# Running the patch-statistics and input-scale stages of the tokenizer pipeline one tile further ahead on the vector and GpSimd engines

A Trainium2 kernel in raw Bass, reviewed for correctness before it was run.

## The reference

~~~python
import numpy as np
import jax
import jax.numpy as jnp
def _softmax(x, axis=-1):
    return jax.nn.softmax(x, axis=axis)
def _gelu(x):
    return jax.nn.gelu(x, approximate=True)
def _silu(x):
    return jax.nn.silu(x)
def _sigmoid(x):
    return jax.nn.sigmoid(x)
def _layernorm(x, axis=-1, eps=1e-05):
    m = jnp.mean(x, axis=axis, keepdims=True)
    v = jnp.var(x, axis=axis, keepdims=True)
    return (x - m) / jnp.sqrt(v + eps)
def _scatter_add(tgt, idx, src, axis=0):
    return tgt.at[idx].add(src)
def _segment_sum(src, seg, n):
    return jax.ops.segment_sum(src, seg, n)
kernel_name = 'mk_vit_tower_d1_tok_img1024_r4_202159'
def setup_inputs(seed: int=0):
    np.random.seed(seed)
    _w = jnp.asarray
    def _rec_inputs():
        import jax
        import jax.numpy as jnp
        _rk = jax.random.key(seed)
        x = -0.00016672 + 0.999947 * jax.random.normal(jax.random.fold_in(_rk, 1), (64, 3, 96, 96), jnp.float32)
        return x
    x = _rec_inputs()
    def _L0_tok_setup():
        import jax, jax.numpy as jnp
        import numpy as np
        B, C, H, W = (64, 3, 96, 96)
        P = 16
        NP = H // P * (W // P)
        PD = C * P * P
        ED = 256
        NCLS = 1
        def _layernorm(x, g, b, eps=1e-05):
            mu = jnp.mean(x, axis=-1, keepdims=True)
            var = jnp.mean(jnp.square(x - mu), axis=-1, keepdims=True)
            return (x - mu) * jax.lax.rsqrt(var + eps) * g + b
        key = jax.random.key(seed)
        ks = jax.random.split(key, 8)
        x = jax.random.normal(ks[0], (B, C, H, W), dtype=jnp.float32)
        ln1_g = jnp.ones((PD,), jnp.float32)
        ln1_b = jnp.zeros((PD,), jnp.float32)
        W_proj = jax.random.normal(ks[1], (PD, ED), jnp.float32) / np.sqrt(PD)
        b_proj = jnp.zeros((ED,), jnp.float32)
        ln2_g = jnp.ones((ED,), jnp.float32)
        ln2_b = jnp.zeros((ED,), jnp.float32)
        cls_token = jax.random.normal(ks[2], (1, NCLS, ED), jnp.float32)
        pos_emb = jax.random.normal(ks[3], (1, NP + NCLS, ED), jnp.float32)
        return {'x': x, 'ln1_g': ln1_g, 'ln1_b': ln1_b, 'W_proj': W_proj, 'b_proj': b_proj, 'ln2_g': ln2_g, 'ln2_b': ln2_b, 'cls_token': cls_token, 'pos_emb': pos_emb}
    _L0_tok_all = _L0_tok_setup()
    _L0_tok_in = {k: v for k, v in _L0_tok_all.items() if k in ('ln1_g', 'ln1_b', 'W_proj', 'b_proj', 'ln2_g', 'ln2_b', 'cls_token', 'pos_emb')}
    del _L0_tok_all
    def _L0_attn_setup():
        import jax, jax.numpy as jnp
        import numpy as np
        B, L, H = (8, 512, 256)
        MASK_IDENTITY = True
        key = jax.random.key(seed)
        ks = jax.random.split(key, 7)
        s = 1.0 / np.sqrt(H)
        return {'x': jax.random.normal(ks[0], (B, L, H), dtype=jnp.float32), 'Wq': jax.random.uniform(ks[1], (H, H), jnp.float32, -s, s), 'bq': jax.random.uniform(ks[2], (H,), jnp.float32, -s, s), 'Wk': jax.random.uniform(ks[3], (H, H), jnp.float32, -s, s), 'bk': jax.random.uniform(ks[4], (H,), jnp.float32, -s, s), 'Wv': jax.random.uniform(ks[5], (H, H), jnp.float32, -s, s), 'bv': jax.random.uniform(ks[6], (H,), jnp.float32, -s, s)}
    _L0_attn_all = _L0_attn_setup()
    _L0_attn_in = {k: v for k, v in _L0_attn_all.items() if k in ('Wq', 'bq', 'Wk', 'bk', 'Wv', 'bv')}
    del _L0_attn_all
    def _L0_ffn_setup():
        import jax, jax.numpy as jnp
        from jax import lax
        import numpy as np
        B, S, D, H, DO, E, K = (4, 512, 256, 1024, 256, 8, 2)
        CAP_FACTOR = 1.5
        LN_EPS = 1e-05
        key = jax.random.key(seed)
        ks = jax.random.split(key, 8)
        s_in = 1.0 / np.sqrt(D)
        s_h = 1.0 / np.sqrt(H)
        return {'x': jax.random.normal(ks[0], (B, S, D), dtype=jnp.float32), 'router_w': jax.random.normal(ks[1], (D, E), dtype=jnp.float32) * s_in, 'router_b': jnp.zeros((E,), dtype=jnp.float32), 'w1': jax.random.normal(ks[2], (E, D, H), dtype=jnp.float32) * s_in, 'b1': jnp.zeros((E, H), dtype=jnp.float32), 'w2': jax.random.normal(ks[3], (E, H, DO), dtype=jnp.float32) * s_h, 'b2': jnp.zeros((E, DO), dtype=jnp.float32), 'ln_g': jnp.ones((DO,), dtype=jnp.float32), 'ln_b': jnp.zeros((DO,), dtype=jnp.float32)}
    _L0_ffn_all = _L0_ffn_setup()
    _L0_ffn_in = {k: v for k, v in _L0_ffn_all.items() if k in ('router_w', 'router_b', 'w1', 'b1', 'w2', 'b2', 'ln_g', 'ln_b')}
    del _L0_ffn_all
    return {'x': x, 'L0_tok_ln1_g': _L0_tok_in['ln1_g'], 'L0_tok_ln1_b': _L0_tok_in['ln1_b'], 'L0_tok_W_proj': _L0_tok_in['W_proj'], 'L0_tok_b_proj': _L0_tok_in['b_proj'], 'L0_tok_ln2_g': _L0_tok_in['ln2_g'], 'L0_tok_ln2_b': _L0_tok_in['ln2_b'], 'L0_tok_cls_token': _L0_tok_in['cls_token'], 'L0_tok_pos_emb': _L0_tok_in['pos_emb'], 'L0_attn_Wq': _L0_attn_in['Wq'], 'L0_attn_bq': _L0_attn_in['bq'], 'L0_attn_Wk': _L0_attn_in['Wk'], 'L0_attn_bk': _L0_attn_in['bk'], 'L0_attn_Wv': _L0_attn_in['Wv'], 'L0_attn_bv': _L0_attn_in['bv'], 'L0_ffn_router_w': _L0_ffn_in['router_w'], 'L0_ffn_router_b': _L0_ffn_in['router_b'], 'L0_ffn_w1': _L0_ffn_in['w1'], 'L0_ffn_b1': _L0_ffn_in['b1'], 'L0_ffn_w2': _L0_ffn_in['w2'], 'L0_ffn_b2': _L0_ffn_in['b2'], 'L0_ffn_ln_g': _L0_ffn_in['ln_g'], 'L0_ffn_ln_b': _L0_ffn_in['ln_b']}
def reference(x, L0_tok_ln1_g, L0_tok_ln1_b, L0_tok_W_proj, L0_tok_b_proj, L0_tok_ln2_g, L0_tok_ln2_b, L0_tok_cls_token, L0_tok_pos_emb, L0_attn_Wq, L0_attn_bq, L0_attn_Wk, L0_attn_bk, L0_attn_Wv, L0_attn_bv, L0_ffn_router_w, L0_ffn_router_b, L0_ffn_w1, L0_ffn_b1, L0_ffn_w2, L0_ffn_b2, L0_ffn_ln_g, L0_ffn_ln_b):
    import jax
    import jax.numpy as jnp
    def _L0_tok_ref(x, ln1_g, ln1_b, W_proj, b_proj, ln2_g, ln2_b, cls_token, pos_emb):
        import jax, jax.numpy as jnp
        import numpy as np
        B, C, H, W = (64, 3, 96, 96)
        P = 16
        NP = H // P * (W // P)
        PD = C * P * P
        ED = 256
        NCLS = 1
        def _layernorm(x, g, b, eps=1e-05):
            mu = jnp.mean(x, axis=-1, keepdims=True)
            var = jnp.mean(jnp.square(x - mu), axis=-1, keepdims=True)
            return (x - mu) * jax.lax.rsqrt(var + eps) * g + b
        b = x.shape[0]
        h, w = (H // P, W // P)
        patches = x.reshape(b, C, h, P, w, P)
        patches = patches.transpose(0, 2, 4, 3, 5, 1).reshape(b, h * w, P * P * C)
        z = _layernorm(patches, ln1_g, ln1_b)
        z = jnp.einsum('bnp,pe->bne', z, W_proj) + b_proj
        z = _layernorm(z, ln2_g, ln2_b)
        cls = jnp.broadcast_to(cls_token, (b, NCLS, ED))
        z = jnp.concatenate([cls, z], axis=1)
        z = z + pos_emb
        return z
    def _L0_attn_ref(x, Wq, bq, Wk, bk, Wv, bv):
        import jax, jax.numpy as jnp
        import numpy as np
        B, L, H = (8, 512, 256)
        MASK_IDENTITY = True
        q = jnp.einsum('blh,oh->blo', x, Wq) + bq
        k = jnp.einsum('blh,oh->blo', x, Wk) + bk
        v = jnp.einsum('blh,oh->blo', x, Wv) + bv
        hidden = q.shape[-1]
        attn = jnp.einsum('blh,bmh->blm', q / hidden, k)
        if MASK_IDENTITY:
            mask_value = -jnp.finfo(attn.dtype).max
            eye = jnp.eye(attn.shape[-1], dtype=bool)
            attn = jnp.where(eye[None, :, :], mask_value, attn)
        attn = jax.nn.softmax(attn, axis=-1)
        return jnp.einsum('blm,bmh->blh', attn, v)
    def _L0_ffn_ref(x, router_w, router_b, w1, b1, w2, b2, ln_g, ln_b):
        import jax, jax.numpy as jnp
        from jax import lax
        import numpy as np
        B, S, D, H, DO, E, K = (4, 512, 256, 1024, 256, 8, 2)
        CAP_FACTOR = 1.5
        LN_EPS = 1e-05
        Bx, Sx, Dx = x.shape
        N = Bx * Sx
        capacity = max(int(N * CAP_FACTOR / E), K)
        logits = jnp.einsum('bsd,de->bse', x, router_w) + router_b
        probs = jax.nn.softmax(logits, axis=-1)
        topv, topi = lax.top_k(probs, K)
        topv = topv / topv.sum(axis=-1, keepdims=True)
        flat_i = topi.reshape(-1)
        flat_v = topv.reshape(-1)
        mask = flat_i[None, :] == jnp.arange(E)[:, None]
        prio = jnp.where(mask, flat_v[None, :], -1.0)
        pv, pp = lax.top_k(prio, capacity)
        valid = pv > 0.0
        tok = jnp.where(valid, pp // K, 0)
        w = jnp.where(valid, pv, 0.0)
        x_flat = x.reshape(N, Dx)
        xin = x_flat[tok]
        h = jax.nn.gelu(jnp.einsum('ecd,edh->ech', xin, w1) + b1[:, None, :], approximate=False)
        out_e = jnp.einsum('ech,eho->eco', h, w2) + b2[:, None, :]
        out_e = out_e * w[..., None]
        out = jnp.zeros((N, DO), dtype=x.dtype)
        out = out.at[tok.reshape(-1)].add(out_e.reshape(-1, DO))
        out = out.reshape(Bx, Sx, DO)
        mu = out.mean(axis=-1, keepdims=True)
        var = out.var(axis=-1, keepdims=True)
        out = (out - mu) / jnp.sqrt(var + LN_EPS) * ln_g + ln_b
        return out
    h = _L0_tok_ref(x, L0_tok_ln1_g, L0_tok_ln1_b, L0_tok_W_proj, L0_tok_b_proj, L0_tok_ln2_g, L0_tok_ln2_b, L0_tok_cls_token, L0_tok_pos_emb)
    h = h + _L0_attn_ref(_layernorm(h, axis=-1), L0_attn_Wq, L0_attn_bq, L0_attn_Wk, L0_attn_bk, L0_attn_Wv, L0_attn_bv)
    h = h + _L0_ffn_ref(_layernorm(h, axis=-1), L0_ffn_router_w, L0_ffn_router_b, L0_ffn_w1, L0_ffn_b1, L0_ffn_w2, L0_ffn_b2, L0_ffn_ln_g, L0_ffn_ln_b)
    return h
_drawn_inputs = setup_inputs
def setup_inputs(seed=0):
    import zlib
    import numpy as np
    out = dict(_drawn_inputs(seed))
    spreads = {'L0_tok_ln1_g': (1.0, 0.2),
     'L0_tok_ln1_b': (0.0, 0.1),
     'L0_tok_b_proj': (0.0, 0.1),
     'L0_tok_ln2_g': (1.0, 0.2),
     'L0_tok_ln2_b': (0.0, 0.1),
     'L0_ffn_router_b': (0.0, 0.1),
     'L0_ffn_b1': (0.0, 0.1),
     'L0_ffn_b2': (0.0, 0.1),
     'L0_ffn_ln_g': (1.0, 0.2),
     'L0_ffn_ln_b': (0.0, 0.1)}
    factors = {'L0_attn_bq': 24.774, 'L0_attn_bk': 64.0}
    for name, (base, spread) in spreads.items():
        noise = np.random.default_rng([zlib.crc32(name.encode()), seed]).standard_normal(out[name].shape)
        drawn = base * np.exp(spread * noise) if base else spread * noise
        out[name] = jnp.asarray(drawn.astype(out[name].dtype))
    for name, factor in factors.items():
        out[name] = (out[name] * factor).astype(out[name].dtype)
    return out
~~~

## The kernel before

This version passed the check below.

Parts that the change does not touch are left out, as marked.

~~~python
from contextlib import ExitStack
import concourse.bass as bass
from concourse import mybir
fp32 = mybir.dt.float32
fp32r = mybir.dt.float32r
bf16 = mybir.dt.bfloat16
i32 = mybir.dt.int32
u32 = mybir.dt.uint32
u16 = mybir.dt.uint16
ALU = mybir.AluOpType
ACT = mybir.ActivationFunctionType
AX = mybir.AxisListType
EPS = 1e-5
MASKED = -3.0e38
def rep(ap, dim, n):
    shape = list(ap.shape)
    shape[dim] = n
    return ap.broadcast_to(shape)
def vit_tower(nc, x, ln1_g, ln1_b, w_proj, b_proj, ln2_g, ln2_b, cls_token, pos_emb,
              wq_t, bq, wk_t, bk, wv_t, bv, router_w, router_b, w1, b1, w2, b2, ln_g, ln_b, out):
    IMAGES, PATCHES, PD = x.shape
    ED = w_proj.shape[1]
    L = PATCHES + 1
    PER = 128 // L
    P = 112
    TILES = -(-IMAGES // PER)
    LIVE_LAST = (IMAGES - PER * (TILES - 1)) * L
    PC = PD // 128
    EC = ED // 128
    E, _, HID = w1.shape
    HC = HID // 128
    CAP = int(IMAGES * L * 1.5 / E)
    JT = -(-CAP // P)
    SLOTS = JT * P
    COLS = E * JT
    PAD = 24
    Q = 2 * TILES
    HALF = PD // 2
    TRASH = Q * P
    WAYS = 16
    SHIFTS = [12, 8, 4, 0]
    ctx = ExitStack()
    with ctx:
        def sb(name, shape, dt=fp32):
            return ctx.enter_context(nc.sbuf_tensor(name, shape, dt))
        def sem(name):
            return ctx.enter_context(nc.semaphore(name))
        x2_rows = nc.dram_tensor("x2_rows", [TILES * P, ED], fp32, kind="Internal").ap()
        y_rows = nc.dram_tensor("y_rows", [TRASH + COLS * P, ED], fp32, kind="Internal").ap()
# ... lines 50 to 89 left out
        ZT = 14
        FILLS = -(-Q // ZT)
        zero = scratch
        GATES = PAD * P
# ... lines 94 to 123 left out
        H = sb("H", [P, TILES, ED])
        LG = sb("LG", [P, E, TILES])
# ... lines 126 to 137 left out
        V = sb("V", [P, E, PAD])
# ... lines 139 to 180 left out
        WS = EC * HID
# ... lines 182 to 200 left out
        pz = ctx.enter_context(nc.psum_tensor("pz", [128, 2, 512], fp32))
        pall = ctx.enter_context(nc.psum_tensor("pall", [128, 6, 512], fp32))
# ... lines 203 to 208 left out
        x_in = [sem("x_in0"), sem("x_in1")]
        x_st = sem("x_st"); x_mv = sem("x_mv"); x_rs0 = sem("x_rs0"); x_rs = sem("x_rs"); x_nb = sem("x_nb"); x_n = sem("x_n")
        xT_ps = sem("xT_ps"); xT_sb = sem("xT_sb"); z_ps = sem("z_ps"); xT_lo = sem("xT_lo"); wp_hi = sem("wp_hi"); c_zb = sem("c_zb")
        z_st = sem("z_st"); z_mv = sem("z_mv"); z_rs0 = sem("z_rs0"); z_rs = sem("z_rs"); z_n = sem("z_n")
# ... lines 213 to 252 left out
        N_W, N_G, N_A, N_L = 16 * 4, 16 * 4 * PER, 16 * 8, 16 * 4
        SKEW = 5
        STEPS = TILES + SKEW
        def pipeline(eng, step, lo_, hi_, first=0):
            assert (hi_ - lo_) % 2 == 0
            for i in range(first, lo_):
                step(i, i % 2)
            with eng.Fori(0, (hi_ - lo_) // 2) as j:
                i = j * 2 + lo_
                step(i, lo_ % 2)
                step(i + 1, (lo_ + 1) % 2)
            for i in range(hi_, STEPS):
                step(i, i % 2)
        def at(t):
            return t if isinstance(t, int) else bass.ds(t, 1)
# ... lines 268 to 278 left out
        def _(sp):
# ... lines 280 to 298 left out
            load_x(1, 1)
            def step(i, par):
                t = i + 2
                if live(t):
                    need(sp, x_n, i + 1)
                    load_x(t, par)
                t = i - 4
# ... lines 306 to 316 left out
                if isinstance(i, int) and 0 <= i - 2 < FILLS:
# ... lines 318 to 320 left out
                    sp.dma_start(yz[:, a:b, :], zero[:, 0:(b - a) * ED].rearrange("p (q f) -> p q f", f=ED))\
                        .then_inc(s_fill, 16)
            pipeline(sp, step, 7, 19)
            def load_w1(e):
                src = w1[e:e + 1] if isinstance(e, int) else w1[bass.ds(e, 1)]
                sp.dma_start(w1r[:, :, :], src.rearrange("a (c p) h -> p (a c) h", p=128)).then_inc(w1_in, 16)
            def load_w2(e):
                src = w2[e:e + 1] if isinstance(e, int) else w2[bass.ds(e, 1)]
                sp.dma_start(w2r[:, :, :], src.rearrange("a (k p) o -> p (a k) o", p=128)).then_inc(w2_in, 16)
            sp.wait_ge(x_n, TILES)
            sp.wait_ge(xT_ps, TILES)
            sp.wait_ge(z_ps, TILES)
# ... lines 333 to 343 left out
            PAIRS = TILES // 2
# ... lines 345 to 380 left out
        def _(act):
# ... lines 382 to 389 left out
            def norm_x(t, par):
                need(act, x_nb, t + 1)
                need(act, xT_ps, t - 1)
                nc.scalar.activation(xn[:, par, :], xin[:, par, :], ACT.Identity, bias=rs[:, 0, 2:3],
                                     scale=rs[:, 0, 1:2]).then_inc(x_n, 1)
            act.wait_ge(c_w, N_W)
            for c in range(PC):
# ... lines 397 to 406 left out
            norm_x(0, 0)
            def step(i, par):
                t = i - 3
                if live(t):
# ... lines 411 to 444 left out
                if live(t):
                    need(act, x2T_ps, t + 1)
                    need(act, l_ps, t)
                    nc.scalar.copy(x2T[:, :], bank(4)[:, 0:EC * P]).then_inc(x2T_sb, 1)
            pipeline(act, step, 6, 20)
            act.wait_ge(r_dl, 1)
            nc.scalar.activation(ed[:, :], dl[:, :], ACT.Exp).then_inc(r_ed, 1)
# ... lines 452 to 527 left out
        def _(pe):
# ... lines 529 to 533 left out
            nc.tensor.matmul(bank(2)[0:2, 0:ED], onesrow[0:1, 0:2], bproj[0:1, :], start=False, stop=True)\
                .then_inc(c_pe, 1)
            def step(i, par):
                odd = (par + 1) % 2
                t = i
                if live(t):
                    need(pe, x_n, t + 1)
                    need(pe, xT_lo, t)
                    for c in range(PC):
# ... lines 543 to 591 left out
                if live(t):
# ... lines 593 to 595 left out
                    need(pe, g_h, t)
                    nc.tensor.matmul(bank(7)[0:P, 0:ED], probT[:, :], v[:, odd, :], start=True, stop=True)\
                        .then_inc(o_ps, 1)
                t = i - 2
# ... lines 600 to 607 left out
                if live(t):
                    need(pe, x1_ok, t + 1)
                    need(pe, x1T_sb, t)
                    for c in range(EC):
                        m = nc.tensor.transpose(bank(6)[:, c * P:(c + 1) * P],
                                                x1[:, odd, c * 128:(c + 1) * 128], ident[0:P, 0:P])
                    m.then_inc(x1T_ps, 1)
                t = i - 4
                if live(t):
# ... lines 617 to 622 left out
                    m.then_inc(x2T_ps, 1)
            pipeline(pe, step, 6, 22)
            pe.wait_ge(l_sb, TILES)
            pe.wait_ge(g_h, TILES)
# ... lines 627 to 644 left out
            pe.wait_ge(r_val, 2)
            for q in range(Q):
                if q % 4 == 0:
                    pe.wait_ge(r_lo, q // 4 + 1)
                m = nc.tensor.matmul(bank(4)[0:P, 0:2 * COLS], ohlo[:, q, :],
                                     ohval[:, q, :, :].rearrange("p a b -> p (a b)"),
                                     start=(q == 0), stop=(q == Q - 1))
            m.then_inc(r_list, 1)
            def transposes(e, par):
                pe.wait_ge(x_lo, e) if not isinstance(e, int) else need(pe, x_lo, e)
                for j in range(JT):
                    pe.wait_ge(g_in[par][j], e_count(e, par, 16))
                    for c in range(EC):
                        m = nc.tensor.transpose(bank(4 + c)[:, j * P:(j + 1) * P],
                                                xg[:, par, j, c * 128:(c + 1) * 128], ident[0:P, 0:P])
                m.then_inc(gT_ps, 1)
            def expert(e, par, last=False):
                pe.wait_ge(w1_lo, e + 1)
                pe.wait_ge(x_lo, e + 1)
                for k in range(HC):
                    need(pe, u_sb, e * HC + k - 3)
                    n = 0
                    for c in range(EC):
                        for w, xs in ((w1h, xgh), (w1h, xgl), (w1l, xgh)):
                            m = nc.tensor.matmul(bank(k % 4)[:, 0:SLOTS], w[:, c, k * 128:(k + 1) * 128], xs[:, c, :],
                                                 start=(n == 0), stop=(n == 3 * EC - 1))
                            n += 1
                    m.then_inc(u_ps, 1)
                if not last:
                    transposes(e + 1, 1 - par)
                for j in range(JT):
                    need(pe, y_sb, e * JT + j - 1)
                    n = 0
                    for k in range(HC):
                        if j == 0:
                            if k % (HC // 2) == 0:
                                pe.wait_ge(w2_lo, e * 2 + 1 + 2 * k // HC)
                            pe.wait_ge(h_lo, e * HC + k + 1)
                        for hs, w in ((hh, w2h), (hh, w2l), (hl, w2h)):
                            m = nc.tensor.matmul(bank(6 + j % 2)[0:P, 0:ED], hs[:, k, j * P:(j + 1) * P], w[:, k, :],
                                                 start=(n == 0), stop=(n == 3 * HC - 1))
                            n += 1
                    m.then_inc(y_ps, 1)
            transposes(0, 0)
            expert(0, 0)
            expert(1, 1)
            with pe.Fori(0, (E - 4) // 2) as j:
                for par in range(2):
                    expert(j * 2 + 2 + par, par)
            expert(E - 2, 0)
            expert(E - 1, 1, last=True)
        @block.vector
        def _(dve):
            V_ = nc.vector
            V_.memset(xin[:, :, :], 0.0).then_inc(s_xz, 1)
            V_.memset(g2m[:, :], 0.0)
            V_.memset(posb[:, :], 0.0)
            V_.memset(posadd[:, :], 0.0).then_inc(s_zero, 1)
            V_.memset(V[:, :, :], 0.0)
            dve.wait_ge(c_w, N_W)
            dve.wait_ge(c_pool, 1)
            V_.tensor_copy(ln1bb[:, :, :], rep(ln1b[:, :].rearrange("p (c a) -> p c a", a=1), 2, 2)).then_inc(c_dve, 1)
            def stats_x(t, par):
                three = 48
                if isinstance(t, int):
                    n = sum(min(PER, IMAGES - PER * s) for s in range(par, t + 1, 2))
                    dve.wait_ge(x_in[par], 16 * n)
                else:
                    dve.wait_ge(x_in[par], (t - par + 2) * (three // 2))
                for hlf in range(2):
                    m = V_.bn_stats(xstat[:, hlf, :], xin[:, par, hlf * HALF:(hlf + 1) * HALF])
                m.then_inc(x_st, 1)
                plain(dve, (x_st, t + 1), (x_nb, t))
                V_.bn_aggr(xmv[:, :], xstat[:, :, :].rearrange("p a b -> p (a b)")).then_inc(x_mv, 1)
            stats_x(0, 0)
            dve.wait_ge(wp_hi, 1)
            for c in range(PC):
                V_.scalar_tensor_tensor(wpl[:, c, :], wproj[:, c, :], ln1g[:, c:c + 1], wph[:, c, :].bitcast(fp32),
                                        ALU.mult, ALU.subtract)
            dve.wait_ge(c_pe, 1)
            V_.tensor_copy(zb[:, :], bank(2)[0:2, 0:ED]).then_inc(c_zb, 1)
            dve.wait_ge(c_zb, 1)
            V_.tensor_copy(zbh[:, :], zb[:, :]).then_inc(c_zb, 1)
            dve.wait_ge(c_zb, 2)
            V_.tensor_tensor(zb[:, :], zb[:, :], zbh[:, :].bitcast(fp32), ALU.subtract).then_inc(c_zb, 1)
            V_.tensor_scalar(zbm[:, :], zbh[:, :].bitcast(fp32), ident[0:2, 0:1], None, ALU.mult).then_inc(c_zb, 1)
            dve.wait_ge(c_zb, 4)
            V_.scalar_tensor_tensor(zbias[:, :], zb[:, :], ident[0:2, 1:2], zbm[:, :], ALU.mult, ALU.add)\
                .then_inc(c_dve, 1)
            def step(i, par):
                odd = (par + 1) % 2
                masked_t, z_t, g_t, h_t = i - 3, i - 1, i - 4, i - 1
                if live(masked_t):
                    t = masked_t
                    if isinstance(t, int) and t == 0:
                        dve.wait_ge(c_pool, 2)
                    plain(dve, (s_ps, t + 1), (p_ok, t), (s_nmx, t))
                    V_.tensor_tensor_reduce(masked[:, :], bank(5)[0:P, 0:P], amask[:, :], 1.0, MASKED,
                                            ALU.add, ALU.max, smax[:, 0:1]).then_inc(s_msk, 1)
                if live(g_t):
                    need(dve, o_ps, g_t + 1)
                    need(dve, g_h, g_t)
                    V_.reciprocal(rinv[:, :], psumr[:, par:par + 1]).then_inc(r_inv, 1)
                if live(masked_t):
                    need(dve, s_msk, masked_t + 1)
                    V_.tensor_scalar(nmax[:, :], smax[:, :], -1.0 / ED, None, ALU.mult).then_inc(s_nmx, 1)
                if live(z_t):
                    t = z_t
                    need(dve, z_rs, t + 1)
                    need(dve, h_g, t)
                    V_.tensor_scalar(zn[:, :], bank(2)[0:P, 0:ED], zmv[:, 0:1], rs[:, 1, 1:2],
                                     ALU.subtract, ALU.mult).then_inc(z_n, 1)
                if live(g_t):
                    t = g_t
                    need(dve, r_inv, t + 1)
                    V_.scalar_tensor_tensor(tile_of(H, t), bank(7)[0:P, 0:ED], rinv[:, 0:1], tile_of(H, t),
                                            ALU.mult, ALU.add).then_inc(g_h, 1)
                t = i
                if live(t):
                    need(dve, xT_sb, t + 1)
                    V_.tensor_tensor(xnTl.rearrange("p (b r) -> p b r", b=2), pz[:, :, 0:3 * P],
                                     xnTh.bitcast(fp32).rearrange("p (b r) -> p b r", b=2),
                                     ALU.subtract).then_inc(xT_lo, 1)
                if live(g_t):
                    t = g_t
                    plain(dve, (g_h, t + 1), (g_mv, t))
                    V_.bn_stats(gstat[:, :], tile_of(H, t)).then_inc(g_st, 1)
                t = i - 2
                if live(t):
                    if isinstance(t, int) and t == 0:
                        dve.wait_ge(c_a, N_A)
                    need(dve, v_ps, t + 1)
                    need(dve, o_ps, t - 1)
                    V_.tensor_tensor(v[:, par, :], bank(4)[0:P, 0:ED], bvb[:, :], ALU.add).then_inc(v_sb, 1)
                if live(g_t):
                    t = g_t
                    plain(dve, (g_st, t + 1), (x2_ok, t))
                    V_.bn_aggr(gmv[:, :], gstat[:, :]).then_inc(g_mv, 1)
                if live(h_t):
                    t = h_t
                    plain(dve, (h_ok, t + 1))
                    V_.bn_stats(hstat[:, :], tile_of(H, t)).then_inc(h_st, 1)
                t = i - 5
                if live(t):
                    need(dve, l_ps, t + 1)
                    V_.tensor_tensor(LG[:, :, at(t)] if not isinstance(t, int) else LG[:, :, t:t + 1],
                                     bank(7)[0:P, 0:E].rearrange("p (e a) -> p e a", a=1),
                                     rbb[:, :].rearrange("p (e a) -> p e a", a=1), ALU.add).then_inc(l_sb, 1)
                if live(h_t):
                    t = h_t
                    plain(dve, (h_st, t + 1), (x1_ok, t))
                    V_.bn_aggr(hmv[:, :], hstat[:, :]).then_inc(h_mv, 1)
                t = i + 1
                if live(t):
                    stats_x(t, odd)
                t = i - 1
                if live(t):
                    need(dve, h_rs, t + 1)
                    need(dve, x1T_ps, t - 1)
                    V_.tensor_scalar(x1[:, odd, :], tile_of(H, t), hmv[:, 0:1], rs[:, 2, 1:2],
                                     ALU.subtract, ALU.mult).then_inc(x1_ok, 1)
                t = i - 4
                if live(t):
                    need(dve, g_rs, t + 1)
                    need(dve, x2T_ps, t - 1)
                    if isinstance(t, int):
                        need(dve, x2_out[par], 16 * (t // 2))
                    else:
                        need(dve, x2_out[par], (t - par) * 8)
                    V_.tensor_scalar(x2[:, par, :], tile_of(H, t), gmv[:, 0:1], rs[:, 3, 1:2],
                                     ALU.subtract, ALU.mult).then_inc(x2_ok, 1)
                if isinstance(i, int) and i == 0:
                    dve.wait_ge(c_g, N_G)
                    V_.tensor_tensor(posb[:, :], posb[:, :], posadd[:, :], ALU.add).then_inc(c_dve, 1)
                if isinstance(i, int) and i == 1:
                    V_.memset(zero[:, :], 0.0).then_inc(s_xz, 1)
                if isinstance(i, int) and i == 6:
                    dve.wait_ge(c_pool, 4)
                    V_.tensor_scalar(thi[:, 0:1], pidx[:, :], WAYS - 1, None, ALU.bitwise_and).then_inc(c_zb, 1)
                    dve.wait_ge(c_zb, 5)
                    V_.tensor_copy(way[:, :], thi[:, 0:1]).then_inc(c_zb, 1)
                    dve.wait_ge(c_zb, 6)
                    for k, sh in enumerate(SHIFTS):
                        unit, nxt = 2.0 ** sh, 2.0 ** SHIFTS[k + 1] if k + 1 < len(SHIFTS) else 0.0
                        V_.tensor_scalar(nextd[:, k:k + 1], way[:, :], nxt - unit, -unit, ALU.mult, ALU.add)
                t = i
                if live(t):
                    need(dve, z_ps, t + 1)
                    need(dve, z_n, t)
                    V_.bn_stats(zstat[:, :], bank(2)[0:P, 0:ED]).then_inc(z_st, 1)
                t = i
                if live(t):
                    plain(dve, (z_st, t + 1))
                    V_.bn_aggr(zmv[:, :], zstat[:, :]).then_inc(z_mv, 1)
            pipeline(dve, step, 7, 19)
            seq = 0
            def link(inst):
                nonlocal seq
                seq += 1
                inst.then_inc(d_seq, 1)
                dve.wait_ge(d_seq, seq)
            def over_e(a):
                return a.rearrange("p e t -> p t e")
            def per_tile(a):
                return rep(a.rearrange("p (a t) -> p a t", a=1), 1, E)
            dve.wait_ge(l_sb, TILES)
            scores = LG
            for k, oh in enumerate((oh1, oh2)):
                link(V_.tensor_reduce(m12[:, k, :], over_e(scores[:, :, :]), AX.X, ALU.max))
                link(V_.tensor_tensor(eqm[:, :, :], scores[:, :, :], per_tile(m12[:, k, :]), ALU.is_equal))
                link(V_.tensor_tensor(eqm[:, :, :], eqm[:, :, :], erev[:, :, :], ALU.mult))
                link(V_.tensor_reduce(f12[:, k, :], over_e(eqm[:, :, :]), AX.X, ALU.max))
                link(V_.tensor_tensor(oh[:, :, :], eqm[:, :, :], per_tile(f12[:, k, :]), ALU.is_equal))
                if k == 0:
                    link(V_.scalar_tensor_tensor(lg2[:, :, :].rearrange("p e t -> p (e t)"),
                                                 oh1[:, :, :].rearrange("p e t -> p (e t)"), MASKED,
                                                 LG[:, :, :].rearrange("p e t -> p (e t)"), ALU.mult, ALU.add))
                    scores = lg2
            V_.tensor_tensor(dl[:, :], m12[:, 1, :], m12[:, 0, :], ALU.subtract).then_inc(r_dl, 1)
            dve.wait_ge(r_ed, 1)
            link(V_.tensor_scalar(dl[:, :], ed[:, :], 1.0, None, ALU.add))
            link(V_.reciprocal(gate[:, 0, :], dl[:, :]))
            link(V_.tensor_tensor(gate[:, 0, :], gate[:, 0, :], valid[:, :], ALU.mult))
            link(V_.tensor_tensor(gate[:, 1, :], gate[:, 0, :], ed[:, :], ALU.mult))
            V_.tensor_tensor(V[:, :, 0:TILES], oh1[:, :, :], per_tile(gate[:, 0, :]), ALU.mult)
            link(V_.tensor_tensor(V2[:, :, :], oh2[:, :, :], per_tile(gate[:, 1, :]), ALU.mult))
            link(V_.tensor_tensor(V[:, :, 0:TILES], V[:, :, 0:TILES], V2[:, :, :], ALU.add))
            dve.wait_ge(s_fill, 16 * FILLS)
            for k in range(2):
                t0, t1 = k * PAD // 2, (k + 1) * PAD // 2
# ... lines 875 to 936 left out
            BIG = 1.5 * 2.0 ** 23
# ... lines 938 to 990 left out
                take_y(e, par, first, last)
            dve.wait_ge(c_l, N_L)
            w1_low(0)
            x_low(0)
            expert(0, 0, first=True)
            expert(1, 1, first=True)
            with dve.Fori(0, (E - 4) // 2) as j:
                for par in range(2):
                    expert(j * 2 + 2 + par, par)
            expert(E - 2, 0)
            expert(E - 1, 1, last=True)
            def summed(q, par, first=False):
                for k in range(2):
                    t = q * 2 + k
                    dve.wait_ge(a_ok, t + 1)
                    if not first:
                        dve.wait_ge(c_d, t - 1)
                    V_.scalar_tensor_tensor(yc[:, k, :], tile_of(yin, t * 2 + 1), col(wtok[:, 1, :], t), ya[:, k, :],
                                            ALU.mult, ALU.add).then_inc(c_ok, 1)
                for k in range(2):
                    t = q * 2 + k
                    dve.wait_ge(c_ok, t + 1)
                    V_.bn_stats(ystat[:, k, :], yc[:, k, :]).then_inc(c_st, 1)
                for k in range(2):
                    t = q * 2 + k
                    plain(dve, (c_st, t + 1)) if first else plain(dve, (c_st, t + 1), (c_rs0, q))
                    V_.bn_aggr(ymv[:, k, :], ystat[:, k, :]).then_inc(c_mv, 1)
                for k in range(2):
                    t = q * 2 + k
                    dve.wait_ge(c_mv, t + 1)
                    if not first:
                        dve.wait_ge(u_ok, t - 1)
                    V_.scalar_tensor_tensor(yd[:, k, :], yc[:, k, :], ymv[:, k, 0:1], lng[:, :],
                                            ALU.subtract, ALU.mult).then_inc(c_d, 1)
            summed(0, 0, True)
            with dve.Fori(0, (TILES // 2 - 1) // 2) as j:
                for par in range(2):
                    summed(j * 2 + 1 + par, 1 - par)
        @block.gpsimd
        def _(pool):
            G = nc.gpsimd
            p_seq = sem("p_seq")
            seq = 0
            def link(inst):
                nonlocal seq
                seq += 1
                inst.then_inc(p_seq, 1)
                pool.wait_ge(p_seq, seq)
            G.memset(neghalf[:, :], -0.5)
            G.memset(onesrow[:, :], 1.0)
            link(G.memset(ident[:, :], 0.0))
            G.affine_select(out=ident[:, :], in_=ident[:, :], compare_op=ALU.not_equal, fill=1.0, base=0,
                            pattern=[[-1, 128]], channel_multiplier=1).then_inc(c_pool, 1)
            link(G.memset(amask[:, :], MASKED))
            for m in range(PER):
                lo_, hi_ = m * L, (m + 1) * L
                blk = amask[:, lo_:hi_]
                link(G.memset(blk, 0.0))
                link(G.affine_select(out=blk, in_=blk, compare_op=ALU.is_ge, fill=MASKED, base=-lo_,
                                     pattern=[[0, L]], channel_multiplier=1))
                link(G.affine_select(out=blk, in_=blk, compare_op=ALU.is_ge, fill=MASKED, base=hi_ - 1,
                                     pattern=[[0, L]], channel_multiplier=-1))
            G.affine_select(out=amask[:, :], in_=amask[:, :], compare_op=ALU.not_equal, fill=MASKED, base=0,
                            pattern=[[-1, P]], channel_multiplier=1).then_inc(c_pool, 1)
            pool.wait_ge(c_pool, 2)
            def rstd(slot, mv, ready, n, mid, done):
                plain(pool, (ready, n))
                G.tensor_scalar(rs[:, slot, 0:1], mv[:, 1:2], EPS, None, ALU.add).then_inc(mid, 1)
                need(pool, mid, n)
                G.tensor_tensor(rs[:, slot, 1:2], rs[:, slot, 0:1], neghalf[:, :], ALU.pow).then_inc(done, 1)
            def scale_x(t):
                rstd(0, xmv, x_mv, t + 1, x_rs0, x_rs)
                plain(pool, (x_rs, t + 1))
                G.tensor_scalar(rs[:, 0, 2:3], xmv[:, 0:1], rs[:, 0, 1:2], -1.0, ALU.mult, ALU.mult).then_inc(x_nb, 1)
            scale_x(0)
            def masks_table():
                G.memset(onesf[:, :], 1.0)
                link(G.memset(onesb[:, :], 1.0))
                G.affine_select(out=below[:, :], in_=onesb[:, :], compare_op=ALU.is_gt, fill=0.0, base=0,
                                pattern=[[1, 128]], channel_multiplier=-1)
                g3 = grp[:, :].rearrange("p (e w) -> p e w", w=WAYS)
                link(G.affine_select(out=g3, in_=onesb[:, :].rearrange("p (e w) -> p e w", w=WAYS), compare_op=ALU.is_ge,
                                     fill=0.0, base=0, pattern=[[-WAYS, E], [0, WAYS]], channel_multiplier=1))
                link(G.affine_select(out=g3, in_=g3, compare_op=ALU.is_ge, fill=0.0, base=WAYS - 1,
                                     pattern=[[WAYS, E], [0, WAYS]], channel_multiplier=-1))
                G.affine_select(out=pick[:, :], in_=onesf[:, 0:E], compare_op=ALU.is_equal, fill=0.0, base=0,
                                pattern=[[-WAYS, E]], channel_multiplier=1).then_inc(c_pool, 1)
            def live_table():
                link(G.memset(valid[:, :], 1.0))
                G.affine_select(out=valid[:, TILES - 1:TILES], in_=valid[:, TILES - 1:TILES], compare_op=ALU.is_gt,
                                fill=0.0, base=LIVE_LAST, pattern=[[0, 1]], channel_multiplier=-1)
                G.affine_select(out=valid[:, 0:TILES - 1], in_=valid[:, 0:TILES - 1], compare_op=ALU.is_gt,
                                fill=0.0, base=PER * L, pattern=[[0, TILES - 1]], channel_multiplier=-1)
                G.memset(keep0[:, :, :], 1.0)
                link(G.memset(row1[:, :], 0.0))
                G.memset(keep0[:, :, 0:1], 0.0)
            def index_table():
                f = dict(allow_small_or_imprecise_dtypes=True)
                G.iota(erev[:, :, :], [[-1, E], [0, TILES]], base=E, channel_multiplier=0, **f)
                G.iota(base1[:, :, :], [[SLOTS, E], [0, TILES]], base=1, channel_multiplier=0, **f)
                G.iota(iorow[:, :], [[1, P]], base=0, channel_multiplier=0, **f)
                G.iota(iorowb[:, :], [[1, P]], base=0, channel_multiplier=0, **f)
                G.iota(qidx[:, :], [[1, 2], [2, TILES]], base=0, channel_multiplier=0, **f)
                G.iota(trash[:, :], [[P, COLS]], base=TRASH + Q, channel_multiplier=1, **f)
                G.iota(row1[:, :], [[0, 1]], base=1, channel_multiplier=1, **f)
                G.iota(pidx[:, :], [[0, 1]], base=0, channel_multiplier=1).then_inc(c_pool, 1)
            def step(i, par):
                t = i - 1
                if live(t):
                    need(pool, z_n, t + 1)
                    if isinstance(t, int) and t == 0:
                        pool.wait_ge(c_g, N_G)
                        pool.wait_ge(c_dve, 3)
                    G.tensor_tensor(tile_of(H, t), zn[:, :], g2m[:, :], ALU.mult).then_inc(h_g, 1)
                    plain(pool, (h_g, t + 1))
                    G.tensor_tensor(tile_of(H, t), tile_of(H, t), posb[:, :], ALU.add).then_inc(h_ok, 1)
                t = i - 4
                if live(t):
                    need(pool, x2_ok, t)
                    rstd(3, gmv, g_mv, t + 1, g_rs0, g_rs)
                t = i - 1
                if live(t):
                    need(pool, x1_ok, t)
                    rstd(2, hmv, h_mv, t + 1, h_rs0, h_rs)
                t = i + 1
                if live(t):
                    need(pool, x_n, t)
                    scale_x(t)
                if isinstance(i, int) and 2 <= i < 5:
                    (masks_table, live_table, index_table)[i - 2]()
                t = i
                if live(t):
                    rstd(1, zmv, z_mv, t + 1, z_rs0, z_rs)
            pipeline(pool, step, 7, 21)
            pool.wait_ge(x2_ok, TILES)
            pool.wait_ge(c_l, N_L)
            with pool.Fori(0, TILES) as t:
                G.tensor_tensor(tile_of(H, t), tile_of(H, t), lnb[:, :], ALU.add).then_inc(hb, 1)
            pool.wait_ge(r_hi, 1)
            G.tensor_tensor(ohval[:, :, 1, :], ohhi[:, :, :], rep(qidx[:, :].rearrange("p (q a) -> p q a", a=1), 2, COLS),
                            ALU.mult).then_inc(r_val, 1)
            pool.wait_ge(r_idx, 1)
            for par in range(2):
                pool.wait_ge(x2_out[par], 16 * (TILES // 2))
            pool.wait_ge(s_fill, 16 * FILLS)
            def icol(buf, e):
                return buf[:, e * JT:(e + 1) * JT] if isinstance(e, int) else buf[:, bass.ds(e * JT, JT)]
            def gather(e, par):
                need(pool, gT_ps, e - 1)
                G.tensor_copy(gst[:, par, :], icol(gidx, e)).then_inc(i_st, 1)
                plain(pool, (i_st, e + 1))
                for j in range(JT):
                    pool.indirect_dma_start(
                        xg[:, par, j, :], None, x2_rows,
                        bass.IndirectOffsetOnAxis(ap=gst[:, par, j:j + 1], axis=0)).then_inc(g_in[par][j], 16)
            def w2_low(e):
                for half in range(2):
                    pool.wait_ge(w2_hi, e * 2 + half + 1)
                    k = half * HC // 2
                    G.tensor_tensor(w2l[:, k:k + HC // 2, :], w2r[:, k:k + HC // 2, :],
                                    w2h[:, k:k + HC // 2, :].bitcast(fp32), ALU.subtract).then_inc(w2_lo, 1)
            def scatter(e, par):
                for j in range(JT):
                    plain(pool, (y_sb, e * JT + j + 1))
                    if j == 0:
                        G.tensor_copy(dst[:, par, :], icol(didx, e)).then_inc(i_dst, 1)
                        plain(pool, (i_dst, e + 1))
                    pool.indirect_dma_start(
                        y_rows, bass.IndirectOffsetOnAxis(ap=dst[:, par, j:j + 1], axis=0),
                        y[:, par, j, :], None).then_inc(y_out[par], 16)
            def serve(e, par, more=True):
                w2_low(e)
                if more:
                    gather(e + 2, par)
                scatter(e, par)
            gather(0, 0)
            gather(1, 1)
            w2_low(0)
            pool.wait_ge(r_idx, 2)
            gather(2, 0)
            scatter(0, 0)
            serve(1, 1)
            with pool.Fori(0, (E - 4) // 2) as j:
                for par in range(2):
                    serve(j * 2 + 2 + par, par)
            serve(E - 2, 0, more=False)
            serve(E - 1, 1, more=False)
            pool.wait_ge(hb, TILES)
            def finish(q, par, first=False):
                if first:
                    plain(pool, (c_mv, q * 2 + 2))
                else:
                    plain(pool, (c_mv, q * 2 + 2), (u_ok, q * 2))
                G.tensor_scalar(yrs[:, 0, :], ymv[:, :, 1], EPS, None, ALU.add).then_inc(c_rs0, 1)
                pool.wait_ge(c_rs0, q + 1)
                G.tensor_tensor(yrs[:, 1, :], yrs[:, 0, :], rep(neghalf[:, :], 1, 2), ALU.pow).then_inc(c_rs, 1)
                if not (isinstance(q, int) and q < 2):
                    pool.wait_ge(o_out[par], 32 * (q // 2) if isinstance(q, int) else (q - par) * 16)
                for k in range(2):
                    t = q * 2 + k
                    plain(pool, (u_ok, t + 1))
                    G.tensor_tensor(yo[:, 2 * par + k, :], yu[:, k, :], tile_of(H, t), ALU.add).then_inc(o_ok, 1)
            finish(0, 0, True)
            finish(1, 1)
            finish(2, 0)
            with pool.Fori(0, (TILES // 2 - 3) // 2) as j:
                for par in range(2):
                    finish(j * 2 + 3 + par, 1 - par)
def kernel(**inputs):
# ... lines 1200 to 1203 left out
    B, C, S, _ = a["x"].shape
    ED = a["L0_tok_W_proj"].shape[1]
    n = round((a["L0_tok_pos_emb"].shape[1] - 1) ** 0.5)
    p = S // n
    E, D, HID = a["L0_ffn_w1"].shape
# ... lines 1209 to 1225 left out
    ins = [nc.dram_tensor(k, v_.shape, mybir.dt.from_np(v_.dtype), kind="ExternalInput").ap()
           for k, v_ in arrays.items()]
    out = nc.dram_tensor("out", (B * (n * n + 1), ED), fp32, kind="ExternalOutput").ap()
# ... lines 1229 to 1232 left out
~~~

## The change

The layernorm statistics of patch tile `i + 2`, rather than `i + 1`, are computed in vector step `i`, and GpSimd derives that tile's scale and bias in the same step. The prologue handles tiles 0 and 1, so the ScalarE normalisation of tile `i + 1` finds its scale ready when its step begins. The GpSimd loop now ends at 19, so that `i + 2` stays below the 22 tiles inside the rolled part.

~~~diff
--- before.py
+++ after.py
@@ -716,8 +716,9 @@
                 m.then_inc(x_st, 1)
                 plain(dve, (x_st, t + 1), (x_nb, t))
                 V_.bn_aggr(xmv[:, :], xstat[:, :, :].rearrange("p a b -> p (a b)")).then_inc(x_mv, 1)
             stats_x(0, 0)
+            stats_x(1, 1)
             dve.wait_ge(wp_hi, 1)
             for c in range(PC):
                 V_.scalar_tensor_tensor(wpl[:, c, :], wproj[:, c, :], ln1g[:, c:c + 1], wph[:, c, :].bitcast(fp32),
                                         ALU.mult, ALU.subtract)
@@ -793,11 +794,11 @@
                 if live(h_t):
                     t = h_t
                     plain(dve, (h_st, t + 1), (x1_ok, t))
                     V_.bn_aggr(hmv[:, :], hstat[:, :]).then_inc(h_mv, 1)
-                t = i + 1
-                if live(t):
-                    stats_x(t, odd)
+                t = i + 2
+                if live(t):
+                    stats_x(t, par)
                 t = i - 1
                 if live(t):
                     need(dve, h_rs, t + 1)
                     need(dve, x1T_ps, t - 1)
@@ -1062,8 +1063,10 @@
                 rstd(0, xmv, x_mv, t + 1, x_rs0, x_rs)
                 plain(pool, (x_rs, t + 1))
                 G.tensor_scalar(rs[:, 0, 2:3], xmv[:, 0:1], rs[:, 0, 1:2], -1.0, ALU.mult, ALU.mult).then_inc(x_nb, 1)
             scale_x(0)
+            pool.wait_ge(x_n, 1)
+            scale_x(1)
             def masks_table():
                 G.memset(onesf[:, :], 1.0)
                 link(G.memset(onesb[:, :], 1.0))
                 G.affine_select(out=below[:, :], in_=onesb[:, :], compare_op=ALU.is_gt, fill=0.0, base=0,
@@ -1111,18 +1114,18 @@
                 t = i - 1
                 if live(t):
                     need(pool, x1_ok, t)
                     rstd(2, hmv, h_mv, t + 1, h_rs0, h_rs)
-                t = i + 1
+                t = i + 2
                 if live(t):
                     need(pool, x_n, t)
                     scale_x(t)
                 if isinstance(i, int) and 2 <= i < 5:
                     (masks_table, live_table, index_table)[i - 2]()
                 t = i
                 if live(t):
                     rstd(1, zmv, z_mv, t + 1, z_rs0, z_rs)
-            pipeline(pool, step, 7, 21)
+            pipeline(pool, step, 7, 19)
             pool.wait_ge(x2_ok, TILES)
             pool.wait_ge(c_l, N_L)
             with pool.Fori(0, TILES) as t:
                 G.tensor_tensor(tile_of(H, t), tile_of(H, t), lnb[:, :], ALU.add).then_inc(hb, 1)
~~~

## The check

The check is the build for the chip, then a run in the instruction-level simulator with its race detector on. The run must end, and the outputs must be finite and agree with the reference within bounds. The ways it can end:

A. it passes
B. a data race: two accesses to the same memory (SBUF, PSUM or DRAM) that nothing orders, a PSUM bank conflict among them
C. a semaphore race: a wait that different increments can meet, or an increment or clear that is not ordered with a wait and can change what the wait sees
D. deadlock or hang: instructions wait on each other for ever, whether the build finds the cycle, the simulator stops, or the run times out
E. NaN or inf turns up in an output or on the way
F. wrong values: finite, but they differ from the reference by more than the check allows
G. a read of memory that was never written or still holds another tile's data, or an access out of bounds
H. the build refuses the kernel: no space, an operand or instruction that the hardware rules do not allow, or a check of the builder such as low-precision accumulation
I. the chip stops the program with an error

## The review, before the run

Sizes: L = 37, PER = 3, TILES = 22, STEPS = 27. The steady loop and the prologue need separate treatment.

**Trip counts.** Both rolled loops now cover i = 7..18, so `t = i + 2` reaches at most 20. Tile 21, with a single image, falls in unrolled step 19 and takes the exact count branch. Leaving GpSimd at 21 would have touched tile 22. Tile `i + 2` has the parity of `i`, so `stats_x(t, par)` is right. The symbolic wait `(t - par + 2) * 24` gives 48 per tile of that parity. Safe.

**`xin` (two slots).** SP loads tile `i + 2` after `need(sp, x_n, i + 1)`, so tile `i` has been normalised. That normalisation follows `x_nb`, `x_mv` and `x_st`, so the statistics reads have finished too. Safe.

**`xmv` (one copy).** `bn_aggr` of tile t waits for `(x_nb, t)`, the end of `scale_x(t - 1)`. This holds for the new prologue call, where it waits for `x_nb` 1. Safe.

**`rs` slot 0 (one copy).** `scale_x(t)` follows `x_n` ≥ t, so ScalarE has finished reading the previous scale and bias. The prologue's `pool.wait_ge(x_n, 1)` does the same for tile 1. Safe.

**Deadlock.** Vector step i already waits for `xT_sb` ≥ i + 1 before `stats_x`, and that implies `norm_x(i)` is done. The load of tile `i + 2` therefore adds no backward edge. It also already waits for `z_rs` ≥ i, from the end of GpSimd step i − 1, after `scale_x(i + 1)`.

GpSimd step i now needs `norm_x(i + 1)` before the z rstd of tile i. That rstd is consumed only in vector step i + 1. The h and g rstd precede the scale in the step. The visible code shows no cycle. Part of the ScalarE body is hidden, which leaves a small residue.

**`xstat` (one copy).** `stats_x` writes it with two `bn_stats` and reads it with `bn_aggr`. Its waits are `x_in[par]` before the writes, then `(x_st, t + 1), (x_nb, t)` before the read. None of them makes the next tile's `bn_stats` wait for the previous `bn_aggr`, that is, for `x_mv` ≥ t. Ordering has to come from what lies between two calls.

- Steady state: in step i the `z_rs` wait follows GpSimd's wait on `x_mv` ≥ i + 2, so the write of tile `i + 2` is ordered.
- Tile 2 in step 0: the `c_zb` waits name vector instructions issued after `bn_aggr(1)`, so it is ordered.
- Tile 1 before the change: it ran in step 0 after `wp_hi`, `c_pe`, the `c_zb` chain and `xT_sb` 1, so it was ordered.
- Tile 1 now: `stats_x(1, 1)` directly follows `stats_x(0, 0)`. The only wait between `bn_aggr(0)` and the first `bn_stats` of tile 1 is `x_in[1]` ≥ 48. SP issues `load_x(1, 1)` before its pipeline, and no visible wait ties that load to `x_mv`. The wait on `x_nb` 1 comes only after both `bn_stats` have been issued.

So tile 1's write to `xstat` can meet tile 0's read with no semaphore between them. Both are vector instructions, so real in-order execution would probably give right values. The question is whether the detector accepts queue order for a write after a read.

Elsewhere the kernel waits in this same case. `plain(dve, (g_h, t + 1), (g_mv, t))` protects `gstat`. `dve.wait_ge(c_d, t - 1)` protects `yc` from the same engine's earlier read. A wait on `x_mv` 1 is what is missing here.

**Numerics, shapes, PSUM.** The arithmetic, operands and banks are unchanged. No new uninitialised read appears, because `xin` is cleared and loaded before both calls.

The place that deserves the least trust is the back-to-back pair `stats_x(0, 0)` and `stats_x(1, 1)`, because of `xstat`.

Chances: A 0.30, B 0.60, C 0.01, D 0.05, E 0.01, F 0.01, G 0.01, H 0.01, I 0.00.

Forecast: B.

## The result

The version failed with a data race.

~~~text
RaceCondition: Single-core race (core 0)
WRITE(xstat) without proper synchronization with prior op READ(xstat) which is DVE instruction #9, but this WRITE is only synchronized with DVE instructions through #8.
Prior Instruction I-2810 : DVE BNStatsAggregate wait:S[x_st]>=1 out=[dt.float32@xmv_set:[[2, 112], [1, 2]]] in=[dt.float32@xstat_set:[[12, 112], [1, 12]]]  update:S[x_mv]++1
Current Instruction I-2812 : DVE BNStats wait:S[x_in1]>=48 out=[dt.float32@xstat_set:[[12, 112], [1, 6]]] in=[dt.float32@stage_set+768:[[4096, 112], [1, 384]]] 
~~~

## The repair

A later version passed the same check. Against the failing version:

~~~diff
--- before.py
+++ after.py
@@ -699,31 +699,31 @@
             V_.memset(xin[:, :, :], 0.0).then_inc(s_xz, 1)
             V_.memset(g2m[:, :], 0.0)
             V_.memset(posb[:, :], 0.0)
             V_.memset(posadd[:, :], 0.0).then_inc(s_zero, 1)
             V_.memset(V[:, :, :], 0.0)
             dve.wait_ge(c_w, N_W)
             dve.wait_ge(c_pool, 1)
             V_.tensor_copy(ln1bb[:, :, :], rep(ln1b[:, :].rearrange("p (c a) -> p c a", a=1), 2, 2)).then_inc(c_dve, 1)
             def stats_x(t, par):
+                need(dve, x_mv, t)
                 three = 48
                 if isinstance(t, int):
                     n = sum(min(PER, IMAGES - PER * s) for s in range(par, t + 1, 2))
                     dve.wait_ge(x_in[par], 16 * n)
                 else:
                     dve.wait_ge(x_in[par], (t - par + 2) * (three // 2))
                 for hlf in range(2):
                     m = V_.bn_stats(xstat[:, hlf, :], xin[:, par, hlf * HALF:(hlf + 1) * HALF])
                 m.then_inc(x_st, 1)
                 plain(dve, (x_st, t + 1), (x_nb, t))
                 V_.bn_aggr(xmv[:, :], xstat[:, :, :].rearrange("p a b -> p (a b)")).then_inc(x_mv, 1)
             stats_x(0, 0)
-            stats_x(1, 1)
             dve.wait_ge(wp_hi, 1)
             for c in range(PC):
                 V_.scalar_tensor_tensor(wpl[:, c, :], wproj[:, c, :], ln1g[:, c:c + 1], wph[:, c, :].bitcast(fp32),
                                         ALU.mult, ALU.subtract)
             dve.wait_ge(c_pe, 1)
             V_.tensor_copy(zb[:, :], bank(2)[0:2, 0:ED]).then_inc(c_zb, 1)
             dve.wait_ge(c_zb, 1)
             V_.tensor_copy(zbh[:, :], zb[:, :]).then_inc(c_zb, 1)
             dve.wait_ge(c_zb, 2)
@@ -789,18 +789,20 @@
                 if live(t):
                     need(dve, l_ps, t + 1)
                     V_.tensor_tensor(LG[:, :, at(t)] if not isinstance(t, int) else LG[:, :, t:t + 1],
                                      bank(7)[0:P, 0:E].rearrange("p (e a) -> p e a", a=1),
                                      rbb[:, :].rearrange("p (e a) -> p e a", a=1), ALU.add).then_inc(l_sb, 1)
                 if live(h_t):
                     t = h_t
                     plain(dve, (h_st, t + 1), (x1_ok, t))
                     V_.bn_aggr(hmv[:, :], hstat[:, :]).then_inc(h_mv, 1)
+                if isinstance(i, int) and i == 0:
+                    stats_x(1, 1)
                 t = i + 2
                 if live(t):
                     stats_x(t, par)
                 t = i - 1
                 if live(t):
                     need(dve, h_rs, t + 1)
                     need(dve, x1T_ps, t - 1)
                     V_.tensor_scalar(x1[:, odd, :], tile_of(H, t), hmv[:, 0:1], rs[:, 2, 1:2],
                                      ALU.subtract, ALU.mult).then_inc(x1_ok, 1)
@@ -1058,20 +1060,18 @@
                 plain(pool, (ready, n))
                 G.tensor_scalar(rs[:, slot, 0:1], mv[:, 1:2], EPS, None, ALU.add).then_inc(mid, 1)
                 need(pool, mid, n)
                 G.tensor_tensor(rs[:, slot, 1:2], rs[:, slot, 0:1], neghalf[:, :], ALU.pow).then_inc(done, 1)
             def scale_x(t):
                 rstd(0, xmv, x_mv, t + 1, x_rs0, x_rs)
                 plain(pool, (x_rs, t + 1))
                 G.tensor_scalar(rs[:, 0, 2:3], xmv[:, 0:1], rs[:, 0, 1:2], -1.0, ALU.mult, ALU.mult).then_inc(x_nb, 1)
             scale_x(0)
-            pool.wait_ge(x_n, 1)
-            scale_x(1)
             def masks_table():
                 G.memset(onesf[:, :], 1.0)
                 link(G.memset(onesb[:, :], 1.0))
                 G.affine_select(out=below[:, :], in_=onesb[:, :], compare_op=ALU.is_gt, fill=0.0, base=0,
                                 pattern=[[1, 128]], channel_multiplier=-1)
                 g3 = grp[:, :].rearrange("p (e w) -> p e w", w=WAYS)
                 link(G.affine_select(out=g3, in_=onesb[:, :].rearrange("p (e w) -> p e w", w=WAYS), compare_op=ALU.is_ge,
                                      fill=0.0, base=0, pattern=[[-WAYS, E], [0, WAYS]], channel_multiplier=1))
                 link(G.affine_select(out=g3, in_=g3, compare_op=ALU.is_ge, fill=0.0, base=WAYS - 1,
@@ -1109,18 +1109,21 @@
                     G.tensor_tensor(tile_of(H, t), tile_of(H, t), posb[:, :], ALU.add).then_inc(h_ok, 1)
                 t = i - 4
                 if live(t):
                     need(pool, x2_ok, t)
                     rstd(3, gmv, g_mv, t + 1, g_rs0, g_rs)
                 t = i - 1
                 if live(t):
                     need(pool, x1_ok, t)
                     rstd(2, hmv, h_mv, t + 1, h_rs0, h_rs)
+                if isinstance(i, int) and i == 0:
+                    pool.wait_ge(x_n, 1)
+                    scale_x(1)
                 t = i + 2
                 if live(t):
                     need(pool, x_n, t)
                     scale_x(t)
                 if isinstance(i, int) and 2 <= i < 5:
                     (masks_table, live_table, index_table)[i - 2]()
                 t = i
                 if live(t):
                     rstd(1, zmv, z_mv, t + 1, z_rs0, z_rs)
~~~

## Which parts matter

Each of these was run through the same check:

- only the part of the repair at lines 708 to 708 (from `three = 48`) of the failing version: passed the check
- only the part of the repair at lines 720 to 720 (from `stats_x(1, 1)`) of the failing version: deadlocked ("DeadlockException: Deadlock detected! / simulate(): machine quiescent with 9 timeline(s) still parked — deadlock: /   core 0 I-2833: parked on SemWait { wait: SyncWait { sync_type: semaphore, id: 112, ant_name: Some("x_st"), wait_mode: sem_ge_imm, wait_value: Some(3), wait_reg: None }, receive_overhead_ns: 11 }")
- only the part of the repair at lines 798 to 798 (from `t = i + 2`) of the failing version: failed with a data race, as before
- only the part of the repair at lines 1067 to 1068 (from `pool.wait_ge(x_n, 1)`) of the failing version: failed with a data race, as before
- only the part of the repair at lines 1118 to 1118 (from `t = i + 2`) of the failing version: failed with a data race, as before

## Why

**The fault.** The change placed `stats_x(1, 1)` directly after `stats_x(0, 0)`. Both calls use the single buffer `xstat`. Each call writes it with two `V_.bn_stats(xstat[:, hlf, :], ...)` and reads it with `V_.bn_aggr(xmv[:, :], xstat...)`.

Counting vector instructions from the top of the block gives five memsets, the `ln1bb` copy (6), two `bn_stats` of tile 0 (7 and 8) and `bn_aggr` of tile 0 (9). That `bn_aggr` is the READ the tool calls DVE instruction #9. Its wait, `S[x_st]>=1`, covers the vector queue through #8.

The next write of `xstat` is tile 1's first `bn_stats`. The message confirms this with `wait:S[x_in1]>=48` and input `stage_set+768`, which is slot 1 of `xin`. That wait counts DMA increments and says nothing about #9. The wait on `x_nb` ≥ 1, which would follow from `x_mv`, stands after both `bn_stats` of tile 1. The write is therefore ordered only after #8, as reported. Queue order alone is not accepted for this write after a read.

Before the change, tile 1's statistics came in step 0. The `c_zb` chain waited in between for vector instructions issued after `bn_aggr(0)`. Bringing the call forward removed that order.

**The repair.** The effective line is `need(dve, x_mv, t)` at the head of `stats_x`. Added alone, it passed. `x_mv` reaches t only when `bn_aggr` of tile t − 1 has completed, so `xstat` is free before tile t writes it. This is real semaphore order on the last reader, so it cures the missing ordering and does not only hide it.

The other repair lines move tile 1 from the prologue into step 0, on the vector engine and on GpSimd. They are not needed for this check. Three of those parts, run alone, gave the same race: the added vector call at 798, the removed GpSimd call at 1067–1068 and the added GpSimd call at 1118. All three leave the back-to-back prologue pair in place.

Removing only the prologue `stats_x(1, 1)` deadlocked. In vector code order, `stats_x(0, 0)` raises `x_st` to 1. Step 0 then calls `stats_x(2, 0)`, whose `bn_stats` raise it to 2. The wait `(x_st, t + 1)` that follows needs 3. The only further increments come from later `stats_x` calls, behind that wait in the same queue, so the vector engine waits for itself. GpSimd's prologue `scale_x(1)` waits for `x_mv` ≥ 2, which the parked `bn_aggr` would have given. The message shows the wait value 3 on `x_st`; that it belongs to tile 2 follows from this count.

The move alone, as a whole and without the `x_mv` wait, was not run. It puts `stats_x(1, 1)` directly before `stats_x(2, 0)`, so the same unordered pair would be expected one tile later.

**Not settled.** The definitions of `need` and `plain` are left out; their effect is read from their use. Whether moving tile 1 gains time is not shown. Since the one-line repair passed, the extra tile of lead and the new loop bound of 19 cause no failure in this check.

## On a chip

Nothing shown settles it. The Trainium skill, page "VectorE: DVE Perf Modes", measures stale data for a read after a write on the same engine with no semaphore, but gives no measurement of a write after a read. From the code, tile 1's first `bn_stats` has 384 inputs per partition to take in while `bn_aggr` reads 12 values, so harm looks unlikely; that is an inference, not a run.

## The review in hindsight

The review was right, in the letter and in the place. The deciding step was to look beyond the semaphores named in `stats_x` and list what stands between two calls: "The only wait between `bn_aggr(0)` and the first `bn_stats` of tile 1 is `x_in[1]` ≥ 48." The tool names the same pair and the same wait.

The review checked three situations separately: the steady state, tile 2 in step 0, and tile 1 before and after the change. That showed the old order had come from the `c_zb` chain and not from `stats_x` itself.

Its doubt whether queue order would suffice was narrowed by the kernel's own habit of waiting in this case for `gstat` and `yc`. The wait it said was missing, on `x_mv` 1, is what `need(dve, x_mv, t)` gives for tile 1, and that line alone passed. No real flaw is found in that argument.

## What to carry to other kernels

When a call that uses a single buffer is moved earlier or placed next to another call of the same kind, list the waits between the last read of one call and the first write of the next; the old order may have come from unrelated code in between. Here the check did not accept queue order on the vector engine for a write after a read, so some wait or an explicit drain must order the writer after the reader; a wait on the reader's own completion semaphore is the direct form. Put that wait inside the helper, where it holds for every call site. When a call is removed from a prologue, count its semaphore's increments again, since here one missing call left a wait for 3 with only 2 increments ahead of it.
